# A change to a kernel

A Trainium2 kernel in Tile. Each change is traced through the code before it is run; then its result is given, and at the end why.

## The inputs

From the reference program:

~~~python
kernel_name = 'mk_seq_preln_d2_jaxref_r8_1abd85'
~~~

The reference program's inputs, by name, type and shape:

~~~text
L0_attn_z: float32 [2, 1024, 128]
L0_attn_wq: float32 [128, 64]
L0_attn_wk: float32 [128, 64]
L0_attn_wv: float32 [128, 64]
L0_attn_fcq_w: float32 [64, 1024]
L0_attn_fcq_b: float32 [1024]
L0_attn_fck_w: float32 [64, 1024]
L0_attn_fck_b: float32 [1024]
L0_attn_fcv_w: float32 [64, 1024]
L0_attn_fcv_b: float32 [1024]
L0_attn_fco_w: float32 [1024, 128]
L0_attn_fco_b: float32 [128]
L0_ffn_router_w: float32 [8, 128]
L0_ffn_up_proj: float32 [8, 128, 256]
L0_ffn_down_proj: float32 [8, 128, 128]
L1_attn_W_kv_down: float32 [128, 128]
L1_attn_W_k_up: float32 [128, 128]
L1_attn_W_v_up: float32 [128, 128]
L1_attn_W_q: float32 [128, 128]
L1_attn_W_q_rope: float32 [128, 32]
L1_attn_W_k_rope: float32 [128, 32]
L1_attn_W_o: float32 [128, 128]
L1_ffn_Wr1: float32 [128, 32]
L1_ffn_br1: float32 [32]
L1_ffn_Wr2: float32 [32, 8]
L1_ffn_br2: float32 [8]
L1_ffn_Ws1: float32 [128, 512]
L1_ffn_bs1: float32 [512]
L1_ffn_Ws2: float32 [512, 128]
L1_ffn_bs2: float32 [128]
L1_ffn_We1: float32 [8, 128, 512]
L1_ffn_be1: float32 [8, 512]
L1_ffn_We2: float32 [8, 512, 128]
L1_ffn_be2: float32 [8, 128]
~~~

## The kernel

This version passes the check below. Parts that the changes do not touch are left out, as marked.

~~~python
import math
from contextlib import ExitStack
from itertools import chain
import concourse.bass as bass
import concourse.tile as tile
from concourse import mybir
from concourse.bass_types import dram_disjoint_views
from concourse._compat import with_exitstack
from concourse.masks import make_identity
F32 = mybir.dt.float32
I32 = mybir.dt.int32
U32 = mybir.dt.uint32
AF = mybir.ActivationFunctionType
ALU = mybir.AluOpType
AX = mybir.AxisListType
ET = mybir.EngineType
P = 128
C = 128
NB = 2
T = 1024
NT = T // P
QB = 512
NQB = T // QB
TPB = QB // P
EPS = 1e-5
NEG = -1e30
H0, D0 = 16, 64
H1, D1, DR = 16, 8, 32
NE = 8
NI = 4
def sorted_tiles(nt):
    return (2 * nt * 128 - NE) // 128 + NE
NS = sorted_tiles(NT)
AHEAD = 7
UP_AHEAD = 3
def bc(ap, shape):
    return ap.to_broadcast(list(shape))
@with_exitstack
def two_layers(ctx, tc, a, out):
    nc = tc.nc
    const = ctx.enter_context(tc.tile_pool(name="const", bufs=1))
    psum = {}
    def enter_psum(stack, ns, nt, na):
        for k, bufs in (("s", ns), ("t", nt), ("a", na)):
            psum[k] = stack.enter_context(tc.tile_pool(name=f"ps{k}", bufs=bufs, space=bass.MemoryType.PSUM))
    small = ctx.enter_context(tc.tile_pool(name="small", bufs=4))
    def wide():
        return psum["s"].tile([P, 2 * QB], F32, tag="s", name="ps_s")
    def bank():
        return psum["t"].tile([P, QB], F32, tag="t", name="ps_t")
    def acc_bank():
        return psum["a"].tile([P, QB], F32, tag="a", name="ps_a")
    def load(pool, name, shape, src, eng):
        t = pool.tile(list(shape), F32, tag=name, name=name)
        eng.dma_start(out=t if len(src.shape) == 2 else t.rearrange("p (a b) -> p a b", b=src.shape[-1])
                      if len(shape) == 2 else t, in_=src)
        return t
    xs = []
    for b in range(NB):
        xb = const.tile([P, NT, C], F32, tag=f"x{b}", name=f"x{b}")
# ... lines 61 to 64 left out
    ident = const.tile([P, P], F32, tag="ident", name="ident")
    make_identity(nc, ident)
    ones_row = const.tile([1, P], F32, tag="ones_row", name="ones_row")
    nc.vector.memset(ones_row, 1.0)
    eps_col = const.tile([P, 1], F32, tag="eps_col", name="eps_col")
    nc.vector.memset(eps_col, EPS)
    neg_half = const.tile([P, 1], F32, tag="neg_half", name="neg_half")
    nc.vector.memset(neg_half, -0.5)
    late0 = ctx.enter_context(ExitStack())
    f0w = late0.enter_context(tc.tile_pool(name="f0w", bufs=1, side="right"))
    enter_psum(ctx, 2, 3, 1)
    def root(r, v, gap=1):
        n = r.shape[1]
        w, z = [small.tile([P, NT], F32, tag=f"rt{k}", name=f"rt{k}", bufs=1)[:, :n] for k in range(2)]
        nc.vector.tensor_scalar(w, v, EPS, None, ALU.add)
        nc.gpsimd.tensor_tensor(r, w, bc(neg_half, [P, n]), ALU.pow)
        for _ in range(gap):
            yield
        nc.vector.tensor_tensor(z, r, r, ALU.mult)
        nc.vector.tensor_tensor(z, z, w, ALU.mult)
        nc.vector.tensor_scalar(z, z, -0.5, 1.5, ALU.mult, ALU.add)
        nc.vector.tensor_tensor(r, r, z, ALU.mult)
    def shift(mv, rstd):
        nm = small.tile([P, NT], F32, tag="shift", name="shift", bufs=2)[:, :rstd.shape[1]]
        nc.vector.scalar_tensor_tensor(nm, mv[:, :, 0], -1.0, rstd, ALU.mult, ALU.mult)
        return nm
    def layernorm_steps(b, pool, got, bufs=2, tag="lnT", first=False, gap=1):
        xb = xs[b]
        stats = small.tile([P, NT, 6], F32, tag="bnst", name="bnst", bufs=2)
        mv = small.tile([P, NT, 2], F32, tag="bnmv", name="bnmv", bufs=2)
# ... lines 95 to 99 left out
        rstd = small.tile([P, NT], F32, tag="rstd", name="rstd", bufs=2)
# ... lines 101 to 107 left out
        lnT = pool.tile([C, T], F32, tag=tag, name=tag, bufs=bufs)
        got.append(lnT)
        ys = []
        for n in range(NT // 2 + 1):
            if n:
                ps = bank()
                for q in range(2):
                    nc.tensor.transpose(ps[:, q * P:(q + 1) * P], ys.pop(0), ident)
                nc.scalar.copy(lnT[:, (n - 1) * 2 * P:n * 2 * P], ps[:, :2 * P])
            if n < NT // 2:
                for t in (2 * n, 2 * n + 1):
                    y = small.tile([P, C], F32, tag="lny", name="lny", bufs=4)
# ... lines 120 to 126 left out
    def picks(lg, nt, softmax_of_top, hots, gates):
        shape = [P, nt, NE]
        rank = rank3[:, :nt, :]
        def t3(tag):
            return small.tile([P, NT, NE], F32, tag=tag, name=tag, bufs=1)[:, :nt, :]
        def t2(tag):
            return small.tile([P, NT, 1], F32, tag=tag, name=tag, bufs=1)[:, :nt, :]
# ... lines 134 to 141 left out
        nc.vector.tensor_tensor(pr, pr, bc(rs, shape), ALU.mult)
        def pick(values, tag, hot):
            m, r = t2(f"r_m{tag}"), t2(f"r_k{tag}")
            eq = t3("r_eq")
            nc.vector.tensor_reduce(m[:, :, 0], values, AX.X, ALU.max)
            nc.vector.tensor_tensor(eq, values, bc(m, shape), ALU.is_equal)
            nc.vector.tensor_tensor(eq, eq, rank, ALU.mult)
            nc.vector.tensor_reduce(r[:, :, 0], eq, AX.X, ALU.max)
            nc.vector.tensor_tensor(hot, eq, bc(r, shape), ALU.is_equal)
            return m
        m1 = pick(pr, "1", hots[0])
        yield
        rest = t3("r_rest")
        nc.vector.scalar_tensor_tensor(rest, hots[0], -2.0, pr, ALU.mult, ALU.add)
        m2 = pick(rest, "2", hots[1])
        yield
        den = t2("r_den")
        g1, g2 = gates
        if softmax_of_top:
            nc.vector.tensor_tensor(den, m2, m1, ALU.subtract)
            nc.scalar.activation(g2, den, AF.Exp, scale=0.5)
            nc.vector.tensor_scalar(den, g2, 1.0, None, ALU.add)
            nc.vector.reciprocal(g1, den)
            nc.vector.tensor_tensor(g2, g2, g1, ALU.mult)
        else:
            nc.vector.tensor_tensor(den, m1, m2, ALU.add)
            nc.vector.reciprocal(den, den)
            nc.vector.tensor_tensor(g1, m1, den, ALU.mult)
            nc.vector.tensor_tensor(g2, m2, den, ALU.mult)
    def gates0(b, got):
        ps = bank()
        for t in range(NT):
            nc.tensor.matmul(ps[:, t * NE:(t + 1) * NE], got[0][:, t * P:(t + 1) * P], router0, start=True, stop=True)
        lg = small.tile([P, NT, NE], F32, tag="r_lg", name="r_lg", bufs=1)
        nc.vector.tensor_copy(lg, ps[:, :NT * NE].rearrange("p (t e) -> p t e", e=NE))
        yield
        hot1, hot2 = [small.tile([P, NT, NE], F32, tag=f"r_h{k}", name=f"r_h{k}", bufs=1) for k in (1, 2)]
        g1, g2 = [small.tile([P, NT, 1], F32, tag=f"r_g{k}", name=f"r_g{k}", bufs=1) for k in (1, 2)]
        yield from picks(lg, NT, False, [hot1, hot2], [g1, g2])
        shape = [P, NT, NE]
        gate = small.tile(shape, F32, tag="gate0", name="gate0", bufs=NB)
        nc.vector.tensor_tensor(hot1, hot1, bc(g1, shape), ALU.mult)
        nc.vector.tensor_tensor(gate, hot2, bc(g2, shape), ALU.mult)
        nc.vector.tensor_tensor(gate, gate, hot1, ALU.add)
        got.append(gate)
    def route0(b, pool, tag, bufs, got, gap):
        yield from layernorm_steps(b, pool, got, bufs, tag, gap=gap)
        yield
        yield from gates0(b, got)
    def experts0(b, got, temp):
        units = [(n, e) for n in range(NQB) for e in range(NE)]
        begun = []
        def step(begin=True):
            lnT, gate = got
            fresh = int(begin and len(units) > 0)
            if fresh:
                n, e = units.pop(0)
                s = wide()
                for k in range(2):
                    nc.tensor.matmul(s[:, k * QB:(k + 1) * QB], up0[:, e, k * P:(k + 1) * P],
                                     lnT[:, n * QB:(n + 1) * QB], start=True, stop=True)
                h = temp[0]()
                nc.scalar.activation(h, s[:, :QB], AF.Silu)
                nc.vector.tensor_tensor(h, h, s[:, QB:], ALU.mult)
                begun.append((n, e, h))
            if len(begun) > fresh:
                n, e, h = begun.pop(0)
                ps = bank()
                for q in range(TPB):
                    nc.tensor.matmul(ps[:, q * C:(q + 1) * C], h[:, q * P:(q + 1) * P], down0[:, e, :],
                                     start=True, stop=True)
                o = temp[1]().rearrange("p (t c) -> p t c", c=C)
                nc.vector.tensor_tensor(o, ps.rearrange("p (t c) -> p t c", c=C),
                                        bc(gate[:, n * TPB:(n + 1) * TPB, e:e + 1], [P, TPB, C]), ALU.mult)
                xv = xs[b][:, n * TPB:(n + 1) * TPB, :]
                nc.gpsimd.tensor_tensor(xv, xv, o, ALU.add)
            return len(units) + len(begun)
        return step
    def places(hots, got):
        nt = hots.shape[2]
        ns = sorted_tiles(nt)
        shape = [P, nt, NE]
        hot = small.tile([P, NT, NE], F32, tag="s_hot", name="s_hot", bufs=1)[:, :nt, :]
        nc.vector.tensor_tensor(hot, hots[:, 0], hots[:, 1], ALU.add)
        below = f1.tile([P, QB], F32, tag="r1", name="below")[:, :P]
        nc.vector.tensor_scalar(below, upper, 0.0, None, ALU.is_lt)
        yield
        flat = hot.rearrange("p t e -> p (t e)")
        n = nt * NE
        ps = bank()
        nc.tensor.matmul(ps[:, :n], below, flat, start=True, stop=True)
        nc.tensor.matmul(ps[:, n:2 * n], ones, flat, start=True, stop=True)
        both = small.tile([P, 2, NT, NE], F32, tag="s_pos", name="s_pos", bufs=1)[:, :, :nt, :]
        nc.vector.tensor_copy(both, ps[:, :2 * n].rearrange("p (k t e) -> p k t e", k=2, e=NE))
        pos, upto_tile = both[:, 0], both[:, 1]
        for t in range(1, nt):
            nc.vector.tensor_tensor(upto_tile[:, t, :], upto_tile[:, t, :], upto_tile[:, t - 1, :], ALU.add)
        yield
        nc.vector.tensor_tensor(pos[:, 1:, :], pos[:, 1:, :], upto_tile[:, :nt - 1, :], ALU.add)
        count = upto_tile[:, nt - 1, :].unsqueeze(2)
        square = [P, NE, NE]
        wide_e = small.tile(square, F32, tag="s_sq", name="s_sq", bufs=1)
        tiles = small.tile([P, NE], F32, tag="s_tl", name="s_tl", bufs=1)
        upto = small.tile([P, 1, NE], F32, tag="s_up", name="s_up", bufs=1)
        nc.vector.tensor_tensor(wide_e, bc(count, square), bc(steps128[:, :, :NE], square), ALU.is_gt)
        nc.vector.tensor_reduce(tiles, wide_e, AX.X, ALU.add)
        nc.vector.tensor_tensor(wide_e, bc(tiles.unsqueeze(1), square), before, ALU.mult)
        nc.vector.tensor_reduce(upto[:, 0, :], wide_e, AX.X, ALU.add)
        base = small.tile([P, 1, NE], F32, tag="s_bs", name="s_bs", bufs=1)
        nc.vector.tensor_tensor(base[:, 0, :], upto[:, 0, :], tiles, ALU.subtract)
        nc.vector.scalar_tensor_tensor(pos, bc(base, shape), float(P), pos, ALU.mult, ALU.add)
        yield
        rows = small.tile([P, 2 * NT], F32, tag="s_rw", name="s_rw", bufs=1)[:, :2 * nt].rearrange("p (k t) -> p k t", k=2)
        for k in range(2):
            nc.vector.tensor_tensor(hots[:, k], hots[:, k], pos, ALU.mult)
            nc.vector.tensor_reduce(rows[:, k], hots[:, k], AX.X, ALU.add)
        ge = small.tile([1, NS, NE], F32, tag="s_ge", name="s_ge", bufs=1)[:, :ns, :]
        ef = small.tile([1, NS], F32, tag="s_ef", name="s_ef", bufs=1)[:, :ns]
        ei = small.tile([1, NS], I32, tag="s_ei", name="s_ei", bufs=2)[:, :ns]
        nc.vector.tensor_tensor(ge, bc(nth[:, :ns].unsqueeze(2), [1, ns, NE]), bc(upto[:1], [1, ns, NE]), ALU.is_ge)
        nc.vector.tensor_reduce(ef, ge, AX.X, ALU.add)
        nc.vector.tensor_scalar(ei, ef, float(NE - 1), None, ALU.min)
        got += [rows, ei]
    def tokens_of(rows, gates, got):
        nt = rows.shape[2]
        ns = sorted_tiles(nt)
        n = 2 * nt
        rows = rows.rearrange("p k t -> p (k t)")
        ge = f1.tile([P, QB], F32, tag="r1", name="ge")[:, :n * (ns + 1)].rearrange("p (n s) -> p n s", n=n)
        nc.vector.tensor_tensor(ge, bc(rows.unsqueeze(2), [P, n, ns + 1]),
                                bc(steps128[:, :, :ns + 1], [P, n, ns + 1]), ALU.is_ge)
        low = small.tile([P, 2 * NT], F32, tag="s_lo", name="s_lo", bufs=1)[:, :n]
        nc.vector.tensor_reduce(low, ge[:, :, 1:], AX.X, ALU.add)
        nc.vector.scalar_tensor_tensor(low, low, -float(P), rows, ALU.mult, ALU.add)
        yield
        tile_hot = a1.tile([P, 2 * QB], F32, tag="hs", name="hot")[:, :2 * n * ns].rearrange("p (n o s) -> p n o s", n=n, o=2)
        nc.vector.tensor_tensor(tile_hot[:, :, 0, :], ge[:, :, :ns], ge[:, :, 1:], ALU.subtract)
        shape = [P, nt, ns]
        for k in range(2):
            th = tile_hot[:, k * nt:(k + 1) * nt]
            nc.vector.tensor_tensor(th[:, :, 1, :], th[:, :, 0, :], bc(gates[:, k].unsqueeze(2), shape), ALU.mult)
            nc.vector.tensor_tensor(th[:, :, 0, :], th[:, :, 0, :], bc(number[:, k, :nt].unsqueeze(2), shape), ALU.mult)
        yield
        place_hot = f1.tile([P, 2 * NT, P], F32, tag="place_hot", name="place_hot")
        for c in range(0, n, TPB):
            w = min(TPB, n - c)
            nc.vector.tensor_tensor(place_hot[:, c:c + w, :], bc(place.unsqueeze(1), [P, w, P]),
                                    bc(low[:, c:c + w].unsqueeze(2), [P, w, P]), ALU.is_equal)
            yield
        at = bank()
        for c in range(n):
            nc.tensor.matmul(at[:2 * ns, :P], tile_hot[:, c].rearrange("p o s -> p (o s)"), place_hot[:, c, :],
                             start=(c == 0), stop=(c == n - 1))
        atT = f1.tile([P, QB], F32, tag="r1", name="atT")[:2 * ns, :P]
        nc.scalar.copy(atT, at[:2 * ns, :P])
        yield
        at = bank()
        nc.tensor.transpose(at[:, :2 * ns], atT, ident[:2 * ns, :2 * ns])
        gate = small.tile([P, NS], F32, tag="s_gt", name="s_gt", bufs=NB)[:, :ns]
        nc.scalar.copy(gate, at[:, ns:2 * ns])
        row = at[:, :ns]
        idx = small.tile([P, NS], F32, tag="s_ix", name="s_ix", bufs=2)[:, :ns]
        nc.vector.scalar_tensor_tensor(idx, row, 0.0, nobody[:, :ns], ALU.is_equal, ALU.mult)
        to = small.tile([P, NS], U32, tag="s_to", name="s_to", bufs=NB)[:, :ns]
        nc.vector.scalar_tensor_tensor(to, row, -1.0, idx, ALU.add, ALU.add)
        idx = small.tile([P, NS], F32, tag="s_ix", name="s_ix", bufs=2)[:, :ns]
        nc.vector.tensor_scalar(idx, row, float(T), -float(T), ALU.is_gt, ALU.mult)
        nc.vector.scalar_tensor_tensor(idx, row, -1.0, idx, ALU.add, ALU.add)
        token = small.tile([P, NS], U32, tag="s_id", name="s_id", bufs=NB)[:, :ns]
        nc.vector.tensor_scalar(token, idx, 0.0, None, ALU.max)
        got += [token, to, gate]
    zero = const.tile([P, 1], F32, tag="zero", name="zero")
    nc.gpsimd.memset(zero, 0.0)
    routed0 = {0: [], 1: []}
    with ExitStack() as st:
        w0 = st.enter_context(tc.tile_pool(name="w0", bufs=1))
        a0 = st.enter_context(tc.tile_pool(name="a0", bufs=1))
        dr = st.enter_context(tc.tile_pool(name="dr0", bufs=2, space=bass.MemoryType.DRAM))
        NP = H0 // 2
        wqk = load(w0, "wqk", [C, 2 * D0], a["wqk"], nc.scalar)
        wv = load(w0, "wv", [C, D0], a["wv"], nc.scalar)
        fcqk = w0.tile([P, H0 * D0], F32, tag="fcqk", name="fcqk")
        for h, k in enumerate(("fcq", "fck")):
            nc.scalar.dma_start(out=fcqk[h * D0:(h + 1) * D0, :], in_=a[k][:D0, :])
        fcv = load(w0, "fcv", [D0, H0 * D0], a["fcv"][:D0, :], nc.scalar)
        bias_rows = a0.tile([P, T], F32, tag="recip", name="bias_rows", bufs=2)[:3 * NP, :P]
        for k, j in zip("qkv", range(0, 3 * NP, NP)):
            nc.sync.dma_start(out=bias_rows[j:j + NP, :], in_=a[f"fc{k}"][D0:D0 + 1, :].rearrange("o (j p) -> (o j) p", p=P))
        bias_cols = w0.tile([P, 3, NP], F32, tag="bias_cols", name="bias_cols")
        bias = {k: bias_cols[:, j, :] for j, k in enumerate("qkv")}
        scaled_bq = w0.tile([P, NP], F32, tag="scaled_bq", name="scaled_bq")
        fco = load(w0, "fco", [P, NP, C], a["fco_w"].rearrange("(j p) c -> p j c", p=P), nc.scalar)
        fco_b = load(w0, "fco_b", [1, C], a["fco_b"], nc.scalar)
        steps128 = const.tile([P, 1, NS + 1], F32, tag="steps128", name="steps128")
        before = const.tile([P, NE, NE], F32, tag="before", name="before")
        nth = const.tile([1, NS], F32, tag="nth", name="nth")
        router0 = load(const, "router0", [C, NE], a["router_w"], nc.gpsimd)
        rank3 = load(const, "rank3", [P, NT, NE], a["c_rank"], nc.gpsimd)
        nc.gpsimd.iota(steps128[:, 0, :], [[P, NS + 1]], base=0, channel_multiplier=0,
                       allow_small_or_imprecise_dtypes=True)
        nc.vector.tensor_tensor(before, bc(rank3[:, :1, :], [P, NE, NE]), rank3.rearrange("p e r -> p r e"), ALU.is_ge)
        nc.gpsimd.iota(nth, [[1, NS]], base=0, channel_multiplier=0, allow_small_or_imprecise_dtypes=True)
        up0 = load(f0w, "up0", [C, NE, 2 * P], a["up_proj"].rearrange("e c d -> c e d"), nc.gpsimd)
        down0 = load(f0w, "down0", [P, NE, C], a["down_proj"].rearrange("e d c -> d e c"), nc.gpsimd)
        def latents(b):
            got = []
            yield from layernorm_steps(b, a0, got, first=(b == 0))
            lnT = got[0]
            zqk = a0.tile([P, T], F32, tag="zqk", name="zqk", bufs=2)
            zv = a0.tile([P, NT, D0], F32, tag="zv", name="zv", bufs=2)
            lat[b] = zqk, zv
            for n in range(NQB):
                yield
                cols = slice(n * QB, (n + 1) * QB)
                ps = bank()
                nc.tensor.matmul(ps, wqk, lnT[:, cols], start=True, stop=True)
                if b == 0 and n == 0:
                    nc.scalar.copy(zqk[:, cols], ps)
                else:
                    nc.vector.tensor_copy(zqk[:, cols], ps)
            yield
            if b == 0:
                for n in range(NQB):
                    project_qk(0, 0, n)
            ps = bank()
            for t in range(NT):
                nc.tensor.matmul(ps[:, t * D0:(t + 1) * D0], lnT[:, t * P:(t + 1) * P], wv, start=True, stop=True)
            nc.vector.tensor_copy(zv.rearrange("p t d -> p (t d)"), ps)
        def output_weights():
            fcvT = w0.tile([P, NP, D0], F32, tag="fcvT", name="fcvT")
            ps = bank()
            for j in range(NP):
                nc.tensor.transpose(ps[:, j * D0:(j + 1) * D0], fcv[:, j * P:(j + 1) * P], ident[:D0, :D0])
            nc.vector.tensor_copy(fcvT.rearrange("p j d -> p (j d)"), ps)
            for n in range(2):
                yield
                ps = bank()
                for q in range(NP // 2):
                    j = n * NP // 2 + q
                    for h in range(2):
                        rows = slice(h * D0, (h + 1) * D0)
                        nc.tensor.matmul(ps[rows, q * C:(q + 1) * C], fcvT[rows, j, :], fco[rows, j, :],
                                         start=True, stop=True)
                nc.scalar.copy(wout[:, n * NP // 2:(n + 1) * NP // 2, :], ps.rearrange("p (j c) -> p j c", c=C))
        def output_bias():
            ps = bank()
            for j in range(NP):
                nc.tensor.matmul(ps[:1, :C], bias["v"][:, j:j + 1], fco[:, j, :],
                                 start=(j == 0), stop=(j == NP - 1))
            row = w0.tile([1, C], F32, tag="obrow", name="obrow")
            nc.vector.tensor_tensor(row, ps[:1, :C], fco_b, ALU.add)
            ps = bank()
            nc.tensor.matmul(ps[:, :C], ones_row, row, start=True, stop=True)
            full = w0.tile([P, C], F32, tag="obias", name="obias")
            nc.vector.tensor_copy(full, ps[:, :C])
            return full
        pairs = {}
        def project_qk(b, pr, n):
            if n == 0:
                qk = a0.tile([P, 2, T], F32, tag="qk", name="qk", bufs=2)
                pairs[b, pr] = qk
            qk = pairs[b, pr]
            z, cols = lat[b][0], slice(n * QB, (n + 1) * QB)
            got = [acc_bank(), bank()]
            for h in range(2):
                rows = slice(h * D0, (h + 1) * D0)
                nc.tensor.matmul(got[h], fcqk[rows, pr * P:(pr + 1) * P], z[rows, cols], start=True, stop=True)
            for h, (scale, add) in enumerate(((1.0 / math.sqrt(D0), scaled_bq), (1.0, bias["k"]))):
                nc.scalar.activation(qk[:, h, cols], got[h], AF.Identity, bias=add[:, pr:pr + 1], scale=scale)
        units = [(b, pr, qt) for b in range(NB) for pr in range(NP) for qt in range(NT)]
        N = len(units)
        probs, probsT, sums, recips, accs, aoTs = {}, {}, {}, {}, {}, {}
        def scores(i):
            b, pr, qt = units[i]
            qk = pairs[b, pr]
            s = [wide(), wide()]
            for n in range(2):
                for h in range(2):
                    rows = slice(h * D0, (h + 1) * D0)
                    nc.tensor.matmul(s[h][:, n * QB:(n + 1) * QB], qk[rows, 0, qt * P:(qt + 1) * P],
                                     qk[rows, 1, n * QB:(n + 1) * QB], start=True, stop=True)
            return s
        def maximum(s):
            nmx = small.tile([P, 1], F32, tag="nmx", name="nmx", bufs=4)
            p = a0.tile([P, T], F32, tag="p", name="p", bufs=4)
            nc.vector.tensor_tensor_reduce(p, s, bc(zero, [P, T]), -1.0, 3e38, ALU.add, ALU.min, nmx)
            return p, nmx
        def exponentials(i, moved):
            b, pr, qt = units[i]
            if qt == 0:
                sums[b, pr] = small.tile([P, 2, NT], F32, tag="ssum0", name="ssum0", bufs=3)
            ssum = sums[b, pr]
            probs[i] = []
            for h, (p, nmx) in enumerate(moved):
                nc.scalar.activation(p, p, AF.Exp, bias=nmx, scale=-1.0, accum_out=ssum[:, h, qt:qt + 1])
                probs[i].append(p)
        def reciprocals(key):
            rs = small.tile([P, 2, NT], F32, tag="rs0", name="rs0", bufs=2)
            nc.vector.reciprocal(rs, sums.pop(key))
            return rs
        def scale(key, rs):
            b, pr = key
            ps = bank()
            nc.tensor.transpose(ps[:2 * NT, :P], rs.rearrange("p h t -> p (h t)"), ident)
            rows = small.tile([2 * NT, P], F32, tag="rsT0", name="rsT0", bufs=2)
            nc.scalar.copy(rows, ps[:2 * NT, :P])
            r = a0.tile([P, T], F32, tag="recip", name="recip", bufs=2)
            flat = dr.tile([2, T], F32, tag="flat", name="flat")
# ... lines 450 to 454 left out
        def fill(i, h):
            ps = [bank(), bank()]
            for k in range(NT):
                for r in range(2):
                    rows = slice(r * 64, (r + 1) * 64)
                    nc.tensor.transpose(ps[r][:, k * 64:(k + 1) * 64], probs[i][h][rows, k * P:(k + 1) * P],
                                        ident[rows, rows])
            return ps
        def evict(i, h, ps, copy):
            for r in range(2):
                copy(probsT[i][h][:, :, r * 64:(r + 1) * 64], ps[r].rearrange("p (j q) -> p j q", q=64))
        def values(i):
            b, pr, qt = units[i]
# ... lines 468 to 470 left out
            acc, zv = accs[key], lat[b][1]
            cols = slice(qt % TPB * P, (qt % TPB + 1) * P)
            for j in range(NT):
                for h in range(2):
# ... lines 475 to 477 left out
            if qt % TPB == TPB - 1:
                if (pr, qt) == (0, TPB - 1):
                    aoTs[b] = a0.tile([P, NP, T], F32, tag="aoT", name="aoT", bufs=2)
                nb = qt // TPB
                nc.vector.tensor_copy(aoTs[b][:, pr, nb * QB:(nb + 1) * QB], acc)
        def project_out(b, t0, nt, js):
            ps = bank()
            for q in range(nt):
                t = t0 + q
                for j in js:
                    nc.tensor.matmul(ps[:, q * C:(q + 1) * C], aoTs[b][:, j, t * P:(t + 1) * P], wout[:, j, :],
                                     start=(j == js[0]), stop=(j == js[-1]))
            xv = xs[b][:, t0:t0 + nt, :].rearrange("p t c -> p (t c)")
            nc.vector.tensor_tensor(xv, ps[:, :nt * C], xv, ALU.add)
        with tc.manual_schedule(engines={ET.PE, ET.DVE, ET.Activation}):
# ... lines 493 to 496 left out
            ps = bank()
            nc.tensor.transpose(ps[:, :3 * NP], bias_rows, ident[:3 * NP, :3 * NP])
            nc.scalar.copy(bias_cols.rearrange("p k j -> p (k j)"), ps[:, :3 * NP])
            nc.scalar.mul(scaled_bq, bias["q"], 1.0 / math.sqrt(D0))
            for _ in first:
                pass
            wout = w0.tile([P, NP, C], F32, tag="wout", name="wout")
            extra = [latents(1), output_weights()]
            routing = route0(0, f0w, "lnT", 1, routed0[0], 1)
            temp = [lambda: a0.tile([P, T], F32, tag="pT", name="h0", bufs=6)[:, :QB],
                    lambda: a0.tile([P, T], F32, tag="p", name="o0", bufs=4)[:, :QB]]
            experts = experts0(0, routed0[0], temp)
            for i in range(N + 3):
                s = scores(i) if i < N else None
                if 1 <= i <= N:
                    probsT[i - 1] = [a0.tile([P, NT, P], F32, tag="pT", name="pT", bufs=6) for _ in range(2)]
                    evict(i - 1, 0, fill(i - 1, 0), nc.scalar.copy)
                if i < N:
                    exponentials(i, [maximum(s[0]), maximum(s[1])])
# ... lines 516 to 549 left out
    w1 = ctx.enter_context(tc.tile_pool(name="w1", bufs=1))
    wkv = load(w1, "wkv", [C, C], a["w_kv_down"], nc.sync)
    wqk1 = {}
    for k in "qk":
        w = w1.tile([C, 3, 2, 64], F32, tag=f"w{k}1", name=f"w{k}1")
# ... lines 555 to 562 left out
    wo1 = w1.tile([H1 * D1, 2, C], F32, tag="wo1", name="wo1")
# ... lines 564 to 566 left out
    cosT = w1.tile([P, T], F32, tag="cosT", name="cosT")
    sinT = w1.tile([P, T], F32, tag="sinT", name="sinT")
    hmask = w1.tile([P, 4], F32, tag="hmask", name="hmask")
    for o in range(2):
        rows, rot = slice(o * 64, o * 64 + 32), slice(o * 64 + 32, o * 64 + 64)
        nc.gpsimd.memset(cosT[rows, :], 1.0)
        nc.gpsimd.memset(sinT[rows, :], 0.0)
# ... lines 574 to 577 left out
    cmask = w1.tile([P, T], F32, tag="cmask", name="cmask")
    nc.gpsimd.memset(cmask[:, :T - P], 0.0)
    nc.sync.dma_start(out=cmask[:, T - P:], in_=a["c_causal"])
    a1 = ctx.enter_context(tc.tile_pool(name="a1", bufs=1))
    vx = a1.tile([P, NT, 4, 104], F32, tag="vx", name="vx")
    nc.gpsimd.memset(vx, 0.0)
    qTs, kTs, ckvs, qms = {}, {}, {}, {}
    def prepare(b):
        got = []
        yield from layernorm_steps(b, a1, got, 1, gap=1 if b else 5)
        lnT = got[0]
        def latents():
            ckvs[b] = a1.tile([C, T], F32, tag="ckv", name="ckv")
            for n in range(NQB):
                yield
                cols = slice(n * QB, (n + 1) * QB)
                ps = bank()
                nc.tensor.matmul(ps, wkv, lnT[:, cols], start=True, stop=True)
                nc.scalar.copy(ckvs[b][:, cols], ps)
        def rotated(k, src, scale, keep, bufs):
            w = wqk1[k].rearrange("c m o d -> c m (o d)")
            keep[b] = o = [a1.tile([P, T], F32, tag=f"{k}{g}", name=f"{k}{g}", bufs=bufs) for g in range(2)]
            for n in range(NQB):
                cols = slice(n * QB, (n + 1) * QB)
                rot = a1.tile([P, QB], F32, tag="rot", name="rot", bufs=2)
                for m, dst, table in ((2, rot, sinT), (0, o[0][:, cols], cosT), (1, o[1][:, cols], cosT)):
                    yield
                    ps = bank()
                    nc.tensor.matmul(ps, w[:, m, :], src[:, cols], start=True, stop=True)
                    nc.vector.scalar_tensor_tensor(dst, ps, scale, table[:, cols], ALU.mult, ALU.mult)
                    if m < 2:
                        nc.gpsimd.tensor_tensor(o[m][:, cols], o[m][:, cols], rot, ALU.add)
        def queries():
            yield from rotated("q", lnT, 1.0 / math.sqrt(D1 + DR), qTs, 1)
# ... lines 612 to 618 left out
    def mask_queries(b, qt):
        qm = a1.tile([P, 8, P], F32, tag="qm", name="qm", bufs=2)
        for g in range(2):
            nc.gpsimd.tensor_tensor(qm[:, g * 4:(g + 1) * 4, :],
                                    bc(qTs[b][g][:, qt * P:(qt + 1) * P].unsqueeze(1), [P, 4, P]),
                                    bc(hmask.unsqueeze(2), [P, 4, P]), ALU.mult)
        qms[b, qt] = qm
    def spread_values(b):
        for n in range(NQB):
            ps = bank()
            for q in range(TPB):
                t = n * TPB + q
                nc.tensor.matmul(ps[:, q * P:(q + 1) * P], ckvs[b][:, t * P:(t + 1) * P], wv1,
                                 start=True, stop=True)
            for h in range(4):
                nc.vector.tensor_copy(vx[:, n * TPB:(n + 1) * TPB, :, h * 32:h * 32 + D1],
                                      ps.rearrange("p (t g h d) -> p t g h d", t=TPB, g=4, d=D1)[:, :, :, h, :])
    with tc.manual_schedule(engines={ET.PE, ET.DVE, ET.Activation, ET.Pool}):
        temp[:] = [lambda: a1.tile([P, 2 * T], F32, tag="pT", name="h0", bufs=2)[:, :QB],
                   lambda: a1.tile([P, 2 * T], F32, tag="p", name="o0", bufs=2)[:, :QB]]
        routing = route0(1, a1, "k0", 2, routed0[1], 5)
        while experts():
            for _ in range(2):
# ... lines 642 to 653 left out
        nc.scalar.activation(small.tile([P, 1], F32, tag="nmx", name="warm", bufs=4), zero, AF.Exp)
        spread_values(0)
    late0.close()
    w2 = ctx.enter_context(tc.tile_pool(name="w2", bufs=1, side="right"))
# ... lines 658 to 662 left out
    bs1h = w2.tile([P, NI], F32, tag="bs1h", name="bs1h")
# ... lines 664 to 669 left out
    f1 = ctx.enter_context(tc.tile_pool(name="f1", bufs=1, side="right"))
    dr1 = ctx.enter_context(tc.tile_pool(name="dr1", bufs=1, space=bass.MemoryType.DRAM))
    normed, results, views = [], [], []
    for b in range(NB):
        normed.append(dr1.tile([T, C], F32, tag="normed", name="normed", bufs=NB))
        results.append(nc.dram_tensor(f"results{b}", (2 * T + NS * P, C), F32).ap())
        views.append(dram_disjoint_views(results[b], NS))
    upper = load(w2, "upper", [P, P], a["c_causal"], nc.gpsimd)
    ones = w2.tile([P, P], F32, tag="ones", name="ones")
    nc.gpsimd.memset(ones, 1.0)
    number = w2.tile([P, 2, NT], F32, tag="number", name="number")
    nc.gpsimd.iota(number, [[T, 2], [P, NT]], base=1, channel_multiplier=1, allow_small_or_imprecise_dtypes=True)
    place = w2.tile([P, P], F32, tag="place", name="place")
    nc.gpsimd.iota(place, [[1, P]], base=0, channel_multiplier=0, allow_small_or_imprecise_dtypes=True)
    nobody = w2.tile([P, NS], F32, tag="nobody", name="nobody")
    nc.gpsimd.iota(nobody, [[P, NS]], base=2 * T + 1, channel_multiplier=1, allow_small_or_imprecise_dtypes=True)
    ys, norms, hots, gains, rows_of, tiles_of = {}, {}, {}, {}, {}, {}
    def route1(b, t0, nt, tag_y, tag_n):
        if t0 == 0:
            y = a1.tile([P, T], F32, tag=tag_y, name="y1", bufs=1 if tag_y == "ckv" else 2)
            ys[b] = y.rearrange("p (t c) -> p t c", c=C)
            norms[b] = a1.tile([C, T], F32, tag=tag_n, name="lnT1", bufs=1 if tag_n == "lnT" else 2)
            gains[b] = small.tile([P, 2, NT], F32, tag="s_g", name="s_g", bufs=NB)
            hots[b] = small.tile([P, 2, NT, NE], F32, tag="s_h", name="s_h", bufs=NB)
        y, lnT = ys[b], norms[b]
        tiles = slice(t0, t0 + nt)
        cols = slice(t0 * P, (t0 + nt) * P)
        n = nt * P
        mv = small.tile([P, NT, 2], F32, tag="bnmv", name="bnmv", bufs=2)
        stats = small.tile([P, NT, 6], F32, tag="bnst", name="bnst", bufs=2)
# ... lines 700 to 703 left out
        rstd = small.tile([P, NT], F32, tag="rstd", name="rstd", bufs=2)[:, tiles]
# ... lines 705 to 711 left out
        for q in range(nt):
            t = t0 + q
            nc.tensor.transpose(ps[:, q * P:(q + 1) * P], y[:, t, :], ident)
        nc.scalar.copy(lnT[:, cols], ps[:, :n])
        if nt > 1:
            nc.sync.dma_start(out=normed[b][t0 * P:(t0 + nt) * P, :].rearrange("(t p) c -> p t c", p=P),
# ... lines 718 to 720 left out
        r1 = f1.tile([P, QB], F32, tag="r1", name="r1")
        nc.vector.memset(r1[32:33, :n], 1.0)
        ps = bank()
        nc.tensor.matmul(ps[:32, :n], wr1, lnT[:, cols], start=True, stop=True)
        nc.vector.tensor_scalar(r1[:32, :n], ps[:32, :n], br1, 0.0, ALU.add, ALU.max)
        yield
        ps = bank()
        for q in range(nt):
            nc.tensor.matmul(ps[:, q * NE:(q + 1) * NE], r1[:33, q * P:(q + 1) * P], wr2, start=True, stop=True)
        logits = small.tile([P, NT, NE], F32, tag="r_lg", name="r_lg", bufs=1)[:, :nt, :]
        nc.vector.tensor_copy(logits, ps[:, :nt * NE].rearrange("p (t e) -> p t e", e=NE))
        yield from picks(logits, nt, True, [hots[b][:, k, tiles, :] for k in range(2)],
                         [gains[b][:, k, tiles].unsqueeze(2) for k in range(2)])
        yield
    def send1(b, nt):
        got = []
        yield from places(hots[b][:, :, :nt], got)
        rows, tiles_of[b] = got
        yield
        got = []
        yield from tokens_of(rows, gains[b][:, :, :nt], got)
        rows_of[b] = got
        yield
    def biased1(ps, bias):
        h = f1.tile([P, NI * P], F32, tag="h1", name="h1", bufs=3)
        nc.vector.tensor_tensor(h.rearrange("p (f t) -> p f t", f=NI), ps.rearrange("p (f t) -> p f t", f=NI),
                                bc(bias.unsqueeze(2), [P, NI, P]), ALU.add)
        th = f1.tile([P, NI * P], F32, tag="th1", name="th1", bufs=1)
        nc.scalar.activation(th, h, AF.Tanh, scale=0.5)
        return h, th
    def hidden1(h, th):
        nc.vector.scalar_tensor_tensor(h, th, 1.0, h, ALU.add, ALU.mult)
        return h
    def expert_weights(e):
        w = f1.tile([C, NI * P], F32, tag="we1", name="we1", bufs=UP_AHEAD + 1)
        nc.sync.dma_start(out=w, in_=a["we1"][bass.ds(e, 1)].rearrange("e c d -> (e c) d"))
        return w
    def experts1(b, nt, early):
        got, xT, vals, up, h, o = {}, {}, {}, {}, {}, {}
        token, to, gate = rows_of[b]
        ns = token.shape[1]
        def fetch(s):
            if s < ns:
                got[s] = f1.tile([P, C], F32, tag="back", name="back", bufs=AHEAD + 1)
                nc.gpsimd.indirect_dma_start(
                    out=got[s], out_offset=None, in_=normed[b][:nt * P, :],
                    in_offset=bass.IndirectOffsetOnAxis(ap=token[:, s:s + 1], axis=0))
        def numbers(s0):
            n = min(TPB, ns - s0)
            _, v = nc.values_load_multi_w_load_instructions(
                tiles_of[b][:, s0:s0 + n], engines={ET.SP, ET.PE, ET.DVE}, min_val=0, max_val=NE - 1,
                skip_runtime_bounds_check_because="a count that is limited to NE - 1")
            for s in range(s0, s0 + n):
                vals[s] = v[s - s0]
        def first(s):
            if s < ns:
                if s % TPB == 0:
                    numbers(s)
                up[s] = expert_weights(vals[s])
# ... lines 780 to 785 left out
        for i in range(-1, ns + 3):
# ... lines 787 to 796 left out
            if 0 <= i < ns:
                ps = bank()
                for f in range(NI):
                    nc.tensor.matmul(ps[:, f * P:(f + 1) * P], up[i][:, f * P:(f + 1) * P], xT[i], start=True, stop=True)
                del up[i]
                h[i] = biased1(ps, be1[:, bass.ds(vals[i] * NI, NI)])
# ... lines 803 to 810 left out
            for q in range(0 if i < 0 else i + 2, min(i + 3, ns)):
                nc.tensor.transpose(ps[:, (2 + q % 2) * C:(3 + q % 2) * C], got.pop(q), ident)
            if 2 <= i <= ns + 1:
                o[j] = f1.tile([P, C], F32, tag="o1", name="o1", bufs=6)
                nc.vector.scalar_tensor_tensor(o[j], ps[:, :C], 0.5, be2[:, bass.ds(vals[j] * C, C)],
                                               ALU.mult, ALU.add)
            for q in range(0 if i < 0 else i + 2, min(i + 3, ns)):
                xT[q] = f1.tile([C, P], F32, tag="xT1", name="xT1", bufs=3)
                nc.scalar.copy(xT[q], ps[:, (2 + q % 2) * C:(3 + q % 2) * C])
    def all_experts1(b, t):
        gate = small.tile([P, 2, NE], F32, tag="gate1", name="gate1", bufs=1)
# ... lines 822 to 826 left out
        for i in range(NE + 3):
# ... lines 828 to 834 left out
            if i < NE:
                ps = bank()
                for f in range(NI):
                    nc.tensor.matmul(ps[:, f * P:(f + 1) * P], up[i][:, f * P:(f + 1) * P], norms[b][:, t * P:(t + 1) * P],
                                     start=True, stop=True)
                h[i] = biased1(ps, be1[:, i * NI:(i + 1) * NI])
            if 2 <= i <= NE + 1:
# ... lines 842 to 846 left out
                o[e] = f1.tile([P, C], F32, tag="o1", name="o1", bufs=6)
                nc.vector.scalar_tensor_tensor(o[e], ps[:, :C], 0.5, be2[:, e * C:(e + 1) * C], ALU.mult, ALU.add)
            yield
    def store(b, t0, nt):
        rows = slice(t0 * P, (t0 + nt) * P)
        nc.sync.dma_start(out=out[b, rows, :].rearrange("(t p) c -> p t c", p=P), in_=xs[b][:, t0:t0 + nt, :])
    def combine1(b, nt, wait):
        for _ in range(wait):
            yield
        z = a1.tile([P, 2, NT, C], F32, tag="pT", name="z", bufs=2)
# ... lines 857 to 869 left out
    def shared1(b, n):
        cols = slice(n * QB, (n + 1) * QB)
        xv = xs[b][:, n * TPB:(n + 1) * TPB, :].rearrange("p t c -> p (t c)")
        begun = None
        def end():
            h, th = begun
            nc.vector.scalar_tensor_tensor(h, th, 1.0, h, ALU.add, ALU.mult)
        for i2 in range(NI // 2):
            hs = a1.tile([P, 2 * QB], F32, tag="hs", name="hs").rearrange("p (i n) -> p i n", i=2)
            for i in (0, 1):
                if i:
                    end()
                f = 2 * i2 + i
                x, h = bank(), hs[:, i, :]
                nc.tensor.matmul(x, ws1[:, f * P:(f + 1) * P], norms[b][:, cols], start=True, stop=True)
                nc.scalar.activation(h, x, AF.Identity, bias=bs1[:, f:f + 1])
                th = a1.tile([P, QB], F32, tag="rot", name="ths", bufs=2)
# ... lines 887 to 892 left out
            for q in range(TPB):
                for i in (0, 1):
                    nc.tensor.matmul(ps[:, q * C:(q + 1) * C], hs[:, i, q * P:(q + 1) * P], ws2[:, 2 * i2 + i, :],
                                     start=(i == 0), stop=(i == 1))
            nc.vector.scalar_tensor_tensor(xv, ps, 0.5, xv, ALU.mult, ALU.add)
            yield
    with ExitStack():
        units = [(b, qt, pr) for b in range(NB) for qt in range(NT) for pr in range(8)]
        N = len(units)
        probs, probsT, sums, recips, accs, outs = {}, {}, {}, {}, {}, {}
        def short(i):
            return i < N and units[i][1] < TPB
        def scores(i):
# ... lines 906 to 912 left out
            for n in range((nk + QB - 1) // QB):
                w = min(QB, nk - n * QB)
                for h in range(2):
                    rows = slice(h * 64, h * 64 + 64)
                    nc.tensor.matmul(s[h][:, n * QB:n * QB + w], qms[b, qt][rows, pr, :],
                                     kTs[b][pr // 4][rows, n * QB:n * QB + w], start=True, stop=True)
            return s
        def maximum(i, s, to):
            nk = (units[i][1] + 1) * P
            nmx = small.tile([P, 1], F32, tag="nmx", name="nmx", bufs=4)
            nc.vector.tensor_tensor_reduce(to[:, :nk], s[:, :nk], cmask[:, T - nk:], -1.0, 3e38,
                                           ALU.add, ALU.min, nmx)
            return nmx
        def maxima(i, s):
            if short(i):
                return s, [maximum(i, s[h], s[h]) for h in range(2)]
            p = a1.tile([P, 2, T], F32, tag="p", name="p", bufs=2)
            return [p[:, h, :] for h in range(2)], [maximum(i, s[h], p[:, h, :]) for h in range(2)], p
        def exponentials(i, s, nmx, p=None):
            b, qt, pr = units[i]
            nk = (qt + 1) * P
            if pr == 0:
                sums[b, qt] = small.tile([P, H1], F32, tag="ssum1", name="ssum1", bufs=2)
            if p is None:
                p = a1.tile([P, 2, T], F32, tag="p", name="p", bufs=2)
            probs[i] = p
            for h in range(2):
                head = pr // 4 * 8 + h * 4 + pr % 4
                nc.scalar.activation(p[:, h, :nk], s[h][:, :nk], AF.Exp, bias=nmx[h], scale=-1.0,
                                     accum_out=sums[b, qt][:, head:head + 1])
        def blocks(i):
            return [(h, j) for h in range(2) for j in range(units[i][1] + 1)]
        def fill(i, f):
            ps = [bank(), bank()]
            for c, (h, j) in enumerate(blocks(i)[8 * f:8 * f + 8]):
                for r in range(2):
                    rows = slice(r * 64, (r + 1) * 64)
                    nc.tensor.transpose(ps[r][:, c * 64:(c + 1) * 64], probs[i][rows, h, j * P:(j + 1) * P],
                                        ident[rows, rows])
            return ps
        def evict(i, f, r, ps, copy):
            n = min(8, len(blocks(i)) - 8 * f)
            copy(probsT[i][:, 8 * f:8 * f + n, r * 64:(r + 1) * 64],
                 ps[r][:, :n * 64].rearrange("p (j q) -> p j q", q=64))
        def reciprocals(key):
            rs = small.tile([P, H1], F32, tag="rs1", name="rs1", bufs=1)
            nc.vector.reciprocal(rs, sums.pop(key))
            full = small.tile([P, H1 + H1 // 2, D1], F32, tag="rsw1", name="rsw1", bufs=1)
            nc.scalar.copy(full[:, :H1, :], bc(rs.unsqueeze(2), [P, H1, D1]))
            nc.scalar.copy(full[:, H1:, :], bc(rs[:, :H1 // 2].unsqueeze(2), [P, H1 // 2, D1]))
            return full.rearrange("p h d -> p (h d)")
        def spread(full):
            ps = bank()
            for k in range(2):
                nc.tensor.matmul(ps[:, k * P:(k + 1) * P], full[:, k * 64:k * 64 + P], ident, start=True, stop=True)
            return ps
        def values(i):
# ... lines 970 to 982 left out
            if pr == 7:
                n = min(2, qt + 1) * P
                r = small.tile([P, 2 * P], F32, tag="recip1", name="recip1", bufs=1)
                nc.vector.tensor_copy(r[:, :n], spread(recips.pop((b, qt)))[:, :n])
                aoT = small.tile([H1 * D1, 2 * P], F32, tag="ao1", name="ao1", bufs=1)
                nc.vector.tensor_tensor(aoT[:, :n], acc[:, :n], r[:, :n], ALU.mult)
                outs[b, qt] = aoT
        def project_out(b, qt):
            ps = bank()
            aoT = outs.pop((b, qt))
            for k in range(min(2, qt + 1)):
                nc.tensor.matmul(ps[:, :C], aoT[:, k * P:(k + 1) * P], wo1[:, k, :], start=(k == 0),
                                 stop=(k == min(1, qt)))
            xv = xs[b][:, qt, :]
            nc.vector.tensor_tensor(xv, ps[:, :C], xv, ALU.add)
        with tc.manual_schedule(engines={ET.PE, ET.DVE, ET.Activation, ET.Pool}):
# ... lines 999 to 1005 left out
            def work(i):
                while side and i >= side[0][0] and next(side[0][1], N) is not None:
                    side.pop(0)
            issued = {}
            def issue(i):
                s = scores(i)
                issued[i] = maxima(i, s)
            for i in range(N + 3):
# ... lines 1014 to 1022 left out
                if 1 <= i <= N:
                    probsT[i - 1] = a1.tile([P, 2 * NT, P], F32, tag="pT", name="pT", bufs=2)
                    ps = fill(i - 1, 0)
                    if not short(i - 1):
                        for r in range(2):
                            evict(i - 1, 0, r, ps, nc.scalar.copy)
                if i < N:
                    if i in issued:
# ... lines 1031 to 1033 left out
                if 1 <= i <= N and short(i - 1):
                    evict(i - 1, 0, 0, ps, nc.vector.tensor_copy)
                    evict(i - 1, 0, 1, ps, nc.scalar.copy)
                if ends:
                    recips[ends] = reciprocals(ends)
# ... lines 1039 to 1066 left out
            def run(*steps):
                return any([next(g, N) is None for g in steps])
            half, rest = shared1(1, 0), chain(route1(1, NT - 1, 1, "k0", "k1"), shared1(1, 1))
            k = 0
            while side:
# ... lines 1072 to 1077 left out
            for k in range(AHEAD):
                run(after)
                run(half) if k % 2 else run(experts)
            while run(experts):
                run(after)
            combining = combine1(0, NT, 6)
            while run(after):
                run(half) or run(rest)
                run(combining)
            while run(half) or run(rest):
                pass
            dense, combining = all_experts1(1, NT - 1), combine1(1, NT - 1, 0)
# ... lines 1090 to 1092 left out
def _arrays(i):
    import numpy as np
    def row(v):
        return np.asarray(v).reshape(1, -1)
    def rotary(w):
        w = np.asarray(w)
        return [w, w[:, DR // 2:], w[:, :DR // 2]]
    def heads_and_rotary(w, r):
        w = np.asarray(w)
        return np.stack([np.concatenate([w[:, g * 64:(g + 1) * 64], *rotary(r)], 1) for g in range(2)])
    a0 = {k: np.asarray(i[f"L0_attn_{k}"]) for k in
          ("z", "wq", "wk", "wv", "fcq_w", "fcq_b", "fck_w", "fck_b", "fcv_w", "fcv_b", "fco_w", "fco_b")}
    f1 = {k: np.asarray(i[f"L1_ffn_{k}"]) for k in
          ("Wr1", "br1", "Wr2", "br2", "Ws1", "bs1", "Ws2", "bs2", "We1", "be1", "We2", "be2")}
    a = {
# ... lines 1108 to 1113 left out
        "wq1": heads_and_rotary(i["L1_attn_W_q"], i["L1_attn_W_q_rope"]),
        "wr1": f1["Wr1"], "br1": f1["br1"].reshape(-1, 1),
        "wr2": np.concatenate([f1["Wr2"], row(f1["br2"])], 0),
        "ws1": f1["Ws1"], "bs1": f1["bs1"].reshape(NI, P).T, "ws2": f1["Ws2"], "bs2": f1["bs2"].reshape(-1, 1),
        "we1": f1["We1"], "be1": f1["be1"].reshape(NE, NI, P).transpose(2, 0, 1),
        "we2": f1["We2"], "be2": f1["be2"],
    }
    for k in "qkv":
# ... lines 1122 to 1135 left out
def kernel(**inputs):
    import concourse.bacc as bacc
    from concourse.bass_utils import run_bass_kernel_spmd
    nc = bacc.Bacc("TRN2", target_bir_lowering=False, num_devices=1)
    arrays = _arrays(inputs)
    aps = {k: nc.dram_tensor(f"in_{k}", v.shape, mybir.dt.from_np(v.dtype), kind="ExternalInput").ap()
           for k, v in arrays.items()}
    out = nc.dram_tensor("out_x", (NB, T, C), F32, kind="ExternalOutput").ap()
    with tile.TileContext(nc) as tc:
        two_layers(tc, aps, out)
    r = run_bass_kernel_spmd(nc, [{f"in_{k}": v for k, v in arrays.items()}], core_ids=[0])
    return r.results[0]["out_x"]
~~~

## The check

Each version is built for the chip and then run in the instruction-level simulator with its race detector on. The run must end, and the outputs must be finite and agree with the reference within bounds. A version can fail by a data race, a semaphore race, a deadlock, NaN or inf, wrong values, a read of memory that it has not written, or a refusal by the build. The simulator fills memory that was never written with NaN and refuses most reads of bytes that still belong to an earlier tile. Tile gives a tile its slot at its first write; tiles of one tag take their slots in the order in which the code first writes them, while other ready work may be reordered; a deadlock over slots is found when the kernel is built.

## Change 1, to the kernel above

~~~diff
--- before.py
+++ after.py
@@ -290,13 +290,18 @@
             yield
         at = bank()
         for c in range(n):
-            nc.tensor.matmul(at[:2 * ns, :P], tile_hot[:, c].rearrange("p o s -> p (o s)"), place_hot[:, c, :],
-                             start=(c == 0), stop=(c == n - 1))
-        atT = f1.tile([P, QB], F32, tag="r1", name="atT")[:2 * ns, :P]
-        nc.scalar.copy(atT, at[:2 * ns, :P])
+            half = slice(c % 2 * 64, c % 2 * 64 + 2 * ns)
+            nc.tensor.matmul(at[half, :P], tile_hot[:, c].rearrange("p o s -> p (o s)"), place_hot[:, c, :],
+                             start=(c < 2), stop=(c >= n - 2))
+        atT = f1.tile([P, QB], F32, tag="r1", name="atT")
+        for h in range(2):
+            half = slice(h * 64, h * 64 + 2 * ns)
+            nc.scalar.copy(atT[half, :P], at[half, :P])
         yield
         at = bank()
-        nc.tensor.transpose(at[:, :2 * ns], atT, ident[:2 * ns, :2 * ns])
+        for h in range(2):
+            half = slice(h * 64, h * 64 + 2 * ns)
+            nc.tensor.matmul(at[:, :2 * ns], atT[half, :P], ident[half, half], start=(h == 0), stop=(h == 1))
         gate = small.tile([P, NS], F32, tag="s_gt", name="s_gt", bufs=NB)[:, :ns]
         nc.scalar.copy(gate, at[:, ns:2 * ns])
         row = at[:, :ns]
~~~

### Trace

1. The diff, in order.
- Hunk part A, the first accumulation: `half = slice(c % 2 * 64, c % 2 * 64 + 2 * ns)`. Even `c` go to partitions from 0 of the `at` bank (tag `t`), odd `c` to partitions from 64. The flags become `start=(c < 2)` and `stop=(c >= n - 2)`.
- Part B, the copy: `atT` becomes the whole `[P, QB]` tile of tag `r1`. Two ScalarE copies fill its rows `half`, columns `:P`.
- Part C, the turn: one `nc.tensor.transpose` becomes two `nc.tensor.matmul` calls with `atT[half, :P]` stationary and `ident[half, half]` moving. Both go into `at[:, :2 * ns]` of a second bank, `start=(h == 0)`, `stop=(h == 1)`.
- No pool, tag, buffer count or hand-written semaphore changes.

2. Sizes. `sorted_tiles(8)` is (2048 - 8) // 128 + 8 = 15 + 8 = 23, so `2 * ns` = 46 and `n` = 16. For `nt` = 7 it is 1784 // 128 + 8 = 13 + 8 = 21, so `2 * ns` = 42 and `n` = 14. The halves are rows 0:46 and 64:110, or 0:42 and 64:106. They do not overlap and stay below 128.

3. Part A by hand, `n` = 16. At c=0: rows 0:46, start true. At c=1: rows 64:110, start true. At c=2 and c=3: start false. At c=8: rows 0:46, neither flag. At c=14: rows 0:46, stop. At c=15: rows 64:110, stop. Each half receives eight matmuls, first with start and last with stop. For `n` = 14 the stops fall at 12 and 13, seven each.

4. Does the start at c=1 clear the bits of the group begun at c=0? The Trainium skill's page on PSUM gives the zero region as the bank times the 32-partition quadrants written. M=46 from partition 0 rounds to quadrants 0 and 1; M=46 from 64 rounds to quadrants 2 and 3. The sets are disjoint, so the group of c=0 keeps its bits and c=2 adds properly.

5. Do the matmuls of part A collide in the bank? Their stationary operand is `tile_hot[:, c]` on all 128 partitions and the moving one is `place_hot[:, c, :]`, also 128. Every one therefore uses the full row range; only the column tile differs, at 0 or 64. Different column tiles may write disjoint partitions of one bank. An output start of 64 is one of the legal starts, as `ps[rows, q * C:(q + 1) * C]` in `output_weights` also shows for a 64-row output. This suspicion does not hold.

6. Part B. Reads `at[half, :P]` cover exactly rows 0:46 and 64:110, all written by the two groups. Rows 46:64 and 110:128 are not read. The copies start at partitions 0 and 64, and dim 0 steps one row on both sides. `atT` is first written here and takes the `r1` slot after `ge`, whose last read was `ge[:, :, :ns]` for `tile_hot`, earlier in the same generator. The width of the tile was already `QB` before slicing. Nothing fails here.

7. Part C, the values. With h=0, out[p, j] = atT[j, p]; with h=1, out[p, j] = atT[64 + j, p], because `ident[64:110, 64:110]` is an identity block. The accumulated sum is the sum of the even and odd parts, which the original chain summed over all `c`. Each (slot, place) has at most one contribution, so one addend is zero. The arithmetic yields the intended matrix: `at[:, :ns]` the row number, `at[:, ns:2 * ns]` the gate.

8. Part C, operands. `atT[64:110, :P]` and `ident[64:110, 64:110]` share start partition 64, K=46. `atT[0:46]` and `ident[0:46]` share start 0, K=46. Output is 128 partitions by 46 fp32, under a bank. Legal for the engine one at a time. Reads are of written bytes: both `atT` halves by step 6, `ident` whole by `make_identity(nc, ident)`.

9. Part C, the pair together. Where do the two matmuls sit in the array? The row part of the tile position comes from where the SBUF operands start: 0 for h=0 and 64 for h=1. A K of 46 takes the two row groups from each start, so these are two different row tiles. The outputs are the same `at[:, :2 * ns]`, one bank, all four quadrants, identical columns. Question: what keeps the second from writing while the first does?

10. Testing that question. Both are on TensorE, adjacent, with no instruction on another engine between them and no data read from one to the other. The dependency between them is a write after write of two TensorE instructions, for which Tile gives queue order only, not a wait for completion; its description names two TensorE writes from different row tiles into one bank as the exception to its PSUM safety. Queue order is not enough: the skill's page on the tensor engine says tiles on different row groups run at once, with starts about 4 ns apart, completing in program order. A 46-column fp32 matmul streams far longer than 4 ns, so the write periods overlap.

11. What the overlap means. The Trainium skill's PSUM page states that two TensorE writes from different row tiles of one tiling mode into one bank and quadrant raise a collision error at four or more fp32 columns. There are 46 or 42 columns here, and every quadrant is shared. The accumulation flags do not order the two: `start=(h == 0)` only sets the bits.

12. Does some line of the passing code do the same thing safely? `fill` writes row group r into its own `ps[r]`. `scores` writes head h into `s[h]`. `project_qk` uses `got = [acc_bank(), bank()]`, one bank per h. `output_weights` does use one bank for two row groups, but sends them to `ps[rows, ...]`, disjoint quadrants. No printed line has two row tiles writing one bank and quadrant back to back, so the new pair is the first.

13. Could intervening work separate them? Both matmuls come from the same loop with no `yield` between, and `manual_schedule(engines={ET.PE, ...})`, where the printed call site covers the generators, keeps their order, so they remain neighbours on the queue. The second weight load targets other row groups and may be pulled ahead, which shortens the gap. Nothing closes the question.

14. The rest after part C. `nc.scalar.copy(gate, at[:, ns:2 * ns])` and the VectorE reads of `row` depend on both writes and get their waits from Tile. The local name `half` in `tokens_of` does not touch the outer `half` of `shared1`. No slot cycle arises: the same two `bank()` calls and one `r1` tile are made as before.

15. Weighing. Part A and part B hold, including the split accumulation over quadrants, and the arithmetic of part C is right. The fault found is in part C: two unordered TensorE writes from row tiles 0 and 64 into the same bank, quadrants and columns, met at the first `tokens_of` run. The forecast is a report of a PSUM bank conflict between the two matmuls. The remaining doubt is whether the detector models concurrency of row tiles; if it does not, the values would agree and the version would pass.

Verdict before the run: it fails with a data race (chance of passing: 17 in 100).

### Result

The version failed with a data race.

~~~text
PsumBankConflict: PSUM bank conflict (core 0): PE WRITE(ps_t_15610) and the earlier PE WRITE(ps_t_15610) both use PSUM bank 5, partitions 0-31, and nothing orders them: the earlier instruction is PE instruction #9757 and engine PE is only synchronized with PE instructions through #9728. PSUM collision: two Tensor Engine matmuls from different row tiles (stationary operands at SBUF partitions 0 and 64, tiling mode 64x128) write the same PSUM bank quadrant (partitions 0-127 and 0-127) without ordering. The PE array runs different row tiles of one tiling mode concurrently; on trn2 this is NRT error 1004 (PSUM_COLLISION) at 4 or more fp32 columns per matmul and silently wrong sums at 1-2 columns.
Prior Instruction I-15611 :  PE Matmult wait:S[Activation_49]>=1058 out=[dt.float32@ps_t_15610_set:[[512, 128], [1, 46]]] in=[dt.float32@ident_67_set:[[128, 46], [1, 46]], dt.float32@atT_15559_set:[[512, 46], [1, 128]]] start_tensor_calc=True stop_tensor_calc=False tile_size=(64, 128) tile_position=(0, 0) 
Current Instruction I-15612 :  PE Matmult out=[dt.float32@ps_t_15610_set:[[512, 128], [1, 46]]] in=[dt.float32@ident_67_set+8256:[[128, 46], [1, 46]], dt.float32@atT_15559_set+32768:[[512, 46], [1, 128]]] start_tensor_calc=False stop_tensor_calc=True tile_size=(64, 128) tile_position=(64, 0)  update:S[PE_49]+=10
~~~

## Trying a fix

Steps 9 to 11 found it: #9757 (I-15611) reads `atT` and `ident` from partition 0, I-15612 from 64, and both write `ps_t_15610`, bank 5. The repair tried here keeps one row tile. Full 128-row operands do so, once the gaps in `atT` are zero.

~~~diff
--- before.py
+++ after.py
@@ -295,4 +295,5 @@
                              start=(c < 2), stop=(c >= n - 2))
         atT = f1.tile([P, QB], F32, tag="r1", name="atT")
+        nc.vector.memset(atT[:, :P], 0.0)
         for h in range(2):
             half = slice(h * 64, h * 64 + 2 * ns)
@@ -302,5 +303,5 @@
         for h in range(2):
             half = slice(h * 64, h * 64 + 2 * ns)
-            nc.tensor.matmul(at[:, :2 * ns], atT[half, :P], ident[half, half], start=(h == 0), stop=(h == 1))
+            nc.tensor.matmul(at[:, :2 * ns], atT[:, :P], ident[:, half], start=(h == 0), stop=(h == 1))
         gate = small.tile([P, NS], F32, tag="s_gt", name="s_gt", bufs=NB)[:, :ns]
         nc.scalar.copy(gate, at[:, ns:2 * ns])
~~~

Both matmuls now take 128 rows from partition 0, so queue order suffices. `ident[:, half]` selects rows 0:46, then 64:110; the zeroed gaps contribute 0, not NaN. The new risk is the VectorE memset as first write of `atT`: it waits for the `r1` slot, whose `ge` was last read earlier on that queue, so no cycle is expected. No tile is added. A later fault hidden by this stop remains possible. Chance of passing: 91 in 100.

The patched version passed the check.

The run confirms that the collision is gone and the values agree; the patched version was not run on a chip. The patch cures the fault: both matmuls lie in one row tile, where queue order is enough. It keeps the split accumulation and both turning matmuls, but gives up their 46-row operands for full rows, and the two ScalarE copies now also wait for the memset. No other printed place needs mending.

## Why change 1 failed

The rule comes from the Trainium skill's PSUM page and the message: different row tiles of one tiling mode run concurrently, and two such writes to one bank and quadrant, with nothing ordering them, collide. Before the change, the single `nc.tensor.transpose` with operands from partition 0 was the only write in its place.

A chip would meet the fault too: page and message both give error 1004 at four or more fp32 columns. The chip itself was not run.

The trace in hindsight. Steps 9 to 11 decided it. Steps 2 and 3 recount correctly: 46 rows and eight matmuls per half for `n` = 16, 42 and seven for 14.

Step 11 has one false clause: "`start=(h == 0)` only sets the bits". By the skill's PSUM page, the first matmul of a group also clears the bits of the zone before it overwrites and sets them. The conclusion that flags give no order stands.

Step 13 leans on a call site of `send1` that is left out. The result settles step 15's doubt: the detector does model concurrent row tiles. The patched version keeps the split accumulation that steps 3 to 5 closed.

To carry over. When two matmuls or transposes take operands that start at different SBUF partitions, as after a split along the contraction, check whether they are different row tiles of one tiling mode that write one PSUM bank and quadrant, in the same columns or not, with no wait or explicit drain between them, since accumulation flags and queue order do not separate them.
